# A change to a kernel

A Trainium2 kernel in raw Bass. Each change is traced through the code before it is run; then its result is given, and at the end why.

## The inputs

From the reference program:

~~~python
kernel_name = 'mk_macaron_d1_jaxref_r8_b66e17'
~~~

The reference program's inputs, by name, type and shape:

~~~text
L0_attn_x: float32 [4, 512, 128]
L0_attn_ln1_g: float32 [128]
L0_attn_ln1_b: float32 [128]
L0_attn_wq: float32 [128, 128]
L0_attn_wk: float32 [128, 128]
L0_attn_wv: float32 [128, 128]
L0_attn_wo: float32 [128, 128]
L0_attn_ln2_g: float32 [128]
L0_attn_ln2_b: float32 [128]
L0_attn_w1: float32 [128, 512]
L0_attn_w2: float32 [512, 128]
L0_ffn_router_W: float32 [128, 8]
L0_ffn_router_b: float32 [8]
L0_ffn_W1: float32 [8, 128, 512]
L0_ffn_b1: float32 [8, 512]
L0_ffn_W2: float32 [8, 512, 128]
L0_ffn_b2: float32 [8, 128]
~~~

## The kernel

This version passes the check below. Parts that the changes do not touch are left out, as marked.

~~~python
import numpy as np
import concourse.bass as bass
from concourse import mybir
from contextlib import ExitStack
P = 128
D = 128
B = 4
S = 512
TOK = B * S
T = TOK // P
GT = S // P
NG = T // GT
NE = 8
F = 512
FC = F // P
H = 16
DH = D // H
# ... lines 18 to 29 stand in the diff
QBASE = 2.0 ** 23
W1_AT, B1_AT, B2_AT, W2_AT, EW = 0, F, F + FC, F + FC + D, F + FC + D + FC * D
CW = W2_AT
def bc(ap, shape):
    return ap.broadcast_to(list(shape))
def macaron_kernel(nc, x_d, g1_d, b1_d, wq_d, wk_d, wv_d, wo_d, g2_d, b2_d, w1_d, w2_d,
                   rw_d, rb_d, ew1_d, eb1_d, ew2_d, eb2_d, out_d):
    f32, bf16, f16 = mybir.dt.float32, mybir.dt.bfloat16, mybir.dt.float16
    i16, i32, u32 = mybir.dt.int16, mybir.dt.int32, mybir.dt.uint32
    ALU, ACT, AX = mybir.AluOpType, mybir.ActivationFunctionType, mybir.AxisListType.X
    x_v = x_d.rearrange("b (t p) d -> p (b t) d", p=P)
    out_v = out_d.rearrange("b (t p) d -> p (b t) d", p=P)
    xn_scr = nc.dram_tensor("xn_scratch", [TOK, D], f32, kind="Internal").ap()
# ... lines 43 to 48 stand in the diff
            return ctx.enter_context(nc.sbuf_tensor(name, shape, dt))
        def sem(name):
            return ctx.enter_context(nc.semaphore(name))
# ... lines 52 to 54 left out
        stat = sb("stat", [P, GT, 6])
        mv = sb("mv", [P, T, 2])
# ... lines 57 to 60 left out
        wq = sb("wq", [D, D])
        wkv = sb("wkv", [D, 2 * D])
        wo = sb("wo", [D, D])
        w1 = sb("w1", [D, F])
        w2 = sb("w2", [P, FC, D])
        rw = sb("rw", [D, NE])
        rwc = sb("rwc", [D, NE])
        avg = sb("avg", [P, P])
        rb = sb("rb", [P, NE])
        gb = sb("gb", [D, 4])
# ... lines 71 to 73 left out
        ones_bf = sb("ones_bf", [P, P], bf16)
        before = sb("before", [P, P], bf16)
# ... lines 76 to 78 left out
        ltE = sb("ltE", [P, NE, NE])
        rowid = sb("rowid", [P, P], f16)
        tileid = sb("tileid", [P, NT])
# ... lines 82 to 87 stand in the diff
        ex = sb("ex", [P, T, NE])
        key = sb("key", [P, T, NE])
        kmax = sb("kmax", [P, T])
        oh = sb("oh", [P, T, NE], bf16)
        psum_e = sb("psum_e", [P, T])
        gate = sb("gate", [P, T])
# ... lines 94 to 99 left out
        eidf = sb("eidf", [P, NT])
        eid = sb("eid", [P, NT], i32)
        v3 = sb("v3", [P, T, NE])
        pos = sb("pos", [P, T])
        qf = sb("qf", [P, T])
# ... lines 105 to 111 stand in the diff
        Xg = sb("Xg", [P, UNROLL, D])
        ewc_own = sb("ewc_own", [P, UNROLL, CW])
        xT = sb("xT", [D, RING, P])
        hT = sb("hT", [P, RING, F])
        ysb = sb("ysb", [P, NT, D])
        Yg = xnT
# ... lines 118 to 136 left out
        bank = [ctx.enter_context(nc.psum_tensor(f"bank{i}", [P, 512], f32)) for i in range(8)]
        x_in = [sem(f"x_in{g}") for g in range(NG)]
        rw_in = sem("rw_in")
        eb_in = sem("eb_in")
        w_in = sem("w_in")
        ew_in = sem("ew_in")
        const_ready = sem("const_ready")
        pool_chain = sem("pool_chain")
        dve_chain = sem("dve_chain")
# ... lines 146 to 149 left out
        stats_ready = sem("stats_ready")
# ... lines 151 to 159 left out
        ex_ready = sem("ex_ready")
        oh_ready = sem("oh_ready")
# ... lines 162 to 168 stand in the diff
        dst_ready = sem("dst_ready")
        g_in = [sem(f"g_in{u}") for u in range(UNROLL)]
        ewc_in = [sem(f"ewc_in{u}") for u in range(UNROLL)]
        xg_T = sem("xg_T")
        xT_ready = sem("xT_ready")
        h_ps = sem("h_ps")
        hT_ready = sem("hT_ready")
# ... lines 176 to 181 stand in the diff
        h1_half_ready = sem("h1_half_ready")
        h1T_ps = sem("h1T_ps")
# ... lines 184 to 215 left out
        PICKS = [[(0, 2), (2, 2)], [(g, 1) for g in range(NG)]]
        def picks(m, g=NG - 1):
            return m * len(PICKS[0]) + 1 + [first + n > g for first, n in PICKS[m]].index(True)
        LN = [(kind, b) for kind in ("m0", "a", "l", "m1") for b in range(B)]
        LN_AT = {k: i + 1 for i, k in enumerate(LN)}
        def uses(ahead):
            return len(range(ahead, NT, UNROLL))
        class Tile:
# ... lines 224 to 229 stand in the diff
                eng.wait_ge(xn_by_act, before + g + 1)
            else:
                eng.wait_ge(xn_ready, m * NG - before + g + 1 - LAST_BY_ACT[m])
# ... lines 233 to 238 left out
        def _(sp):
            for g in range(NG):
                sp.dma_start(x[:, g * GT:(g + 1) * GT, :], x_v[:, g * GT:(g + 1) * GT, :]).then_inc(x_in[g], 16)
            sp.dma_start(rw[:, :], rw_d).then_inc(rw_in, 16)
            sp.dma_start(rb[:, :], rb_d.unsqueeze(0).broadcast_to([P, NE])).then_inc(rw_in, 16)
            sp.dma_start(eb1r[:, :], eb1_d.rearrange("e (c p) -> (e c) p", p=P)).then_inc(eb_in, 16)
            sp.dma_start(ew[:, :, B2_AT:W2_AT], eb2_d.unsqueeze(0).broadcast_to([P, NE, D])).then_inc(ew_in, 16)
# ... lines 246 to 282 stand in the diff
                else:
                    sp.wait_ge(out_ready, n + 1)
                sp.dma_start(out_v[:, g * GT:(g + 1) * GT, :], x[:, g * GT:(g + 1) * GT, :]).then_inc(out_done, 16)
            sp.wait_ge(out_done, 16 * NG)
        @block.gpsimd
        def _(pool):
            chain = [0]
            def link(ins):
                chain[0] += 1
                ins.then_inc(pool_chain, 1)
                pool.wait_ge(pool_chain, chain[0])
            g = nc.gpsimd
            g.memset(ident[:, :], 0.0).then_inc(pool_chain, 1)
            g.memset(ones_bf[:, :], 1.0).then_inc(pool_chain, 1)
            g.memset(bmask[:, :, :], 1.0).then_inc(pool_chain, 1)
            g.memset(hmask[:, :], 1.0).then_inc(pool_chain, 1)
# ... lines 299 to 305 stand in the diff
                            pattern=[[-1, P]], channel_multiplier=1).then_inc(const_ready, 1)
            g.iota(prefer[:, :], [[-1, NE]], base=NE, channel_multiplier=0,
                   allow_small_or_imprecise_dtypes=True).then_inc(const_ready, 1)
            g.affine_select(out=before[:, :], in_=before[:, :], compare_op=ALU.is_gt, fill=0.0, base=0,
                            pattern=[[1, P]], channel_multiplier=-1).then_inc(const_ready, 1)
            g.affine_select(out=ltE[:, :, :], in_=ltE[:, :, :], compare_op=ALU.is_gt, fill=0.0, base=0,
                            pattern=[[1, NE], [-1, NE]], channel_multiplier=0).then_inc(const_ready, 1)
            def normaliser(at):
                kind, n = LN[at]
                pool.wait_ge(stats_ready, at + 1)
                a, ts = at % 2, slice(n * GT, (n + 1) * GT)
                v = mv[:, ts, 1:2]
                g.tensor_scalar(vin[:, a, :, 0:1], v, 1.0, EPS, ALU.mult, ALU.add).then_inc(pool_chain, 1)
                chain[0] += 1
                if kind == "l" or kind == "m0" and n < LAST_BY_ACT[0] or kind == "m1" and n < LAST_BY_ACT[1]:
                    g.tensor_scalar(nmean[:, a, :, :], mv[:, ts, 0:1], -1.0, None, ALU.mult).then_inc(pool_chain, 1)
                    chain[0] += 1
                    pool.wait_ge(pool_chain, chain[0])
                    link(g.tensor_tensor(out=rstd[:, ts, 0:1], in0=vin[:, a, :, 0:1], in1=mhalf[:, :, 0:1], op=ALU.pow))
                    g.tensor_tensor(out=shift[:, ts, 0:1], in0=rstd[:, ts, 0:1], in1=nmean[:, a, :, :],
                                    op=ALU.mult).then_inc(rstd_ready, 1)
                    return
                if kind != "a":
                    pool.wait_ge(pool_chain, chain[0])
# ... lines 330 to 332 left out
                g.tensor_scalar(vin[:, a, :, 1:2], v, 1.0 + EPS, EPS * EPS, ALU.mult, ALU.add).then_inc(pool_chain, 1)
                g.tensor_scalar(nmean[:, a, :, :], mv[:, ts, 0:1], -1.0, None, ALU.mult).then_inc(pool_chain, 1)
                chain[0] += 2
                pool.wait_ge(pool_chain, chain[0])
                for f, done in ((1, rstd_ready), (0, rstd0_ready)):
                    link(g.tensor_tensor(out=rstd[:, ts, f:f + 1], in0=vin[:, a, :, f:f + 1], in1=mhalf[:, :, f:f + 1],
                                         op=ALU.pow))
                    g.tensor_tensor(out=shift[:, ts, f:f + 1], in0=rstd[:, ts, f:f + 1], in1=nmean[:, a, :, :],
                                    op=ALU.mult).then_inc(done, 1)
            pool.wait_ge(const_ready, 2)
            for at in range(NG):
                normaliser(at)
            g.iota(rowid[:, :], [[1, P]], base=0, channel_multiplier=0,
                   allow_small_or_imprecise_dtypes=True).then_inc(const_ready, 1)
            g.iota(tileid[:, :], [[1, NT]], base=0, channel_multiplier=0,
                   allow_small_or_imprecise_dtypes=True).then_inc(const_ready, 1)
            link(g.iota(token1[:, :], [[P, T]], base=1, channel_multiplier=1,
# ... lines 350 to 355 stand in the diff
                g.affine_select(out=m_, in_=m_, compare_op=ALU.is_ge, fill=0.0, base=DH - 1,
                                pattern=[[-s_, n_] for s_, n_ in pat], channel_multiplier=-1).then_inc(const_ready, 1)
            g.memset(gelu_bias[:, :], -0.1 * HALF).then_inc(const_ready, 1)
            g.memset(vx[:, :, :, D:D + 1], 1.0).then_inc(ones_ready, 1)
            def move_rows(m):
                def gather(k):
                    if k >= UNROLL:
                        pool.wait_ge(xg_T, m * NT + k - UNROLL + 1)
                    g.indirect_dma_start(out=Xg[:, k % UNROLL, :], out_offset=None, in_=xn_scr,
                                         in_offset=bass.IndirectOffsetOnAxis(ap=srcu[:, k:k + 1], axis=0)
                                         ).then_inc(g_in[k % UNROLL], 16)
                def scatter(k):
# ... lines 368 to 387 stand in the diff
                g.tensor_tensor(out=x[:, ts, :], in0=Yg[:, ts, :], in1=x[:, ts, :], op=ALU.add).then_inc(done, 1)
            def residuals(b):
                pool.wait_ge(h2_ready, b + 1)
# ... lines 391 to 400 stand in the diff
                if b + 1 < B:
                    residuals(b + 1)
                normaliser(LN_AT["m1", b] - 1)
            move_rows(1)
            combine(1, POOL_GROUP, out_by_pool)
        @block.scalar
        def _(act):
            A = nc.scalar.activation
            def take_xn(m, g):
                act.wait_ge(xnT_ps, m * NG + g + 1)
                A(xnT[:, g * GT:(g + 1) * GT, :], bank[xn_bank(m, g)][:, :], ACT.Copy).then_inc(xnT_ready, 1)
            def exponentials(m):
                act.wait_ge(lg_ready, picks(m))
                A(ex[:, :, :], lg[:, :, :], ACT.Exp).then_inc(ex_ready, 1)
            def experts(m):
                for k in range(NT):
                    t = Tile(k)
                    act.wait_ge(h_ps, m * NT + 1 + t.k)
                    for c in range(FC):
                        last = A(hT[:, t.slot, c * P:(c + 1) * P], bank[2 + t.parity][:, c * P:(c + 1) * P],
                                 ACT.Relu, bias=ewc[t.ahead][:, B1_AT + c:B1_AT + c + 1])
                    last.then_inc(hT_ready, 1)
            def renormalise(m, g):
                act.wait_ge(rstd_ready, LN_AT[f"m{m}", g])
                for t in range(g * GT, (g + 1) * GT):
                    last = A(xn[:, t, :], x[:, t, :], ACT.Identity, scale=rstd[:, t, 0:1], bias=shift[:, t, 0:1])
# ... lines 427 to 436 left out
            for g in range(LAST_BY_ACT[0]):
                store_xn(g)
# ... lines 439 to 444 stand in the diff
            def norm1(b):
                act.wait_ge(h1T_ps, b + 1)
                A(h1T[:, b % 2, :], bank[0][:, :], ACT.Identity, scale=gb[:, 0:1], bias=gb[:, 1:2]
                  ).then_inc(h1T_ready, 1)
            def normal1(b):
                act.wait_ge(rstd_ready, LN_AT["a", b])
                for t in range(b * GT, (b + 1) * GT if b else GT // 2):
                    last = A(h1[:, b % 2, t % GT, :], x[:, t, :], ACT.Identity, scale=rstd[:, t, 1:2], bias=shift[:, t, 1:2])
                last.then_inc(h1_ready, 1)
            def attention_input(b):
                act.wait_ge(rstd0_ready, b + 1)
                for t in range(b * GT, (b + 1) * GT):
                    last = A(xi[:, t, :], x[:, t, :], ACT.Identity, scale=rstd[:, t, 0:1], bias=shift[:, t, 0:1])
                last.then_inc(xi_ready, 1)
            def take_kv(b):
                s = b % 2
                act.wait_ge(k_ps, b + 1)
                A(ek[:, s, :, :], bank[3][:, :].rearrange("p (t d) -> p t d", d=D), ACT.Exp)
                A(rk[:, s, :, :], bank[3][:, :].rearrange("p (t d) -> p t d", d=D), ACT.Relu).then_inc(k_out, 1)
                act.wait_ge(v_ps, b + 1)
                A(vx[:, s, :, 0:D], bank[4][:, :].rearrange("p (t d) -> p t d", d=D), ACT.Copy).then_inc(v_out, 1)
            def take_q(b):
# ... lines 467 to 469 left out
                A(rq[:, s, :], bank[2][:, :], ACT.Relu).then_inc(q_out, 1)
            def normal2(b):
                act.wait_ge(rstd_ready, LN_AT["l", b])
# ... lines 473 to 490 left out
            for b in range(B):
# ... lines 492 to 503 left out
                A(attT[:, b % 2, :], bank[1][:, :], ACT.Copy).then_inc(attT_ready, 1)
# ... lines 505 to 528 left out
        def _(pe):
            mm = nc.tensor.matmul
            def keep_warm(n):
                for _ in range(n):
                    mm(bank[2][:, :], ones_bf[:, :], bc(ones_bf[:, :].unsqueeze(1), [P, 4, P]), start=True, stop=True)
            pe.wait_ge(const_ready, 2)
            keep_warm(WARM_START // 2)
            def turn_xn(m, g):
# ... lines 537 to 540 left out
                if g >= 2 - m:
                    pe.wait_ge(xnT_ready, m * NG + g - 1 + m)
# ... lines 543 to 546 left out
            def logits(m, g):
                pe.wait_ge(xnT_ready, m * NG + g + 1)
# ... lines 549 to 551 left out
                at = 0 if m else g % 2 * GT
                for j in range(GT):
                    last = mm(bank[logits_bank(m, g)][:, (at + j) * NE:(at + j + 1) * NE], xnT[:, g * GT + j, :], rwc[:, :], start=True, stop=True)
                last.then_inc(logits_ps, 1)
            def ranks(m):
# ... lines 557 to 581 stand in the diff
                    pe.wait_ge(g_in[t.ahead], 16 * (m * uses(t.ahead) + 1 + t.round))
                    nc.tensor.transpose(bank[t.parity][:, 0:P], Xg[:, t.ahead, :], ident[:, :]).then_inc(xg_T, 1)
                def up(k):
# ... lines 585 to 587 left out
                    for c in range(FC):
                        last = mm(bank[2 + t.parity][:, c * P:(c + 1) * P], ewc[t.ahead][:, c * P:(c + 1) * P],
                                  xT[:, t.slot, :], start=True, stop=True)
                    last.then_inc(h_ps, 1)
                def down(k):
                    t = Tile(k)
                    pe.wait_ge(hT_ready, m * NT + 1 + t.k)
                    if k + 1 == NT:
                        pe.wait_ge(y_ready, m * NT + t.k - 1)
                    for c in range(FC):
                        last = mm(bank[4 + t.parity][:, 0:D], hT[:, t.slot, c * P:(c + 1) * P],
                                  ew[:, bass.ds(e[k], 1), W2_AT + c * D:W2_AT + (c + 1) * D].squeeze(1), start=c == 0, stop=c == FC - 1)
# ... lines 600 to 612 left out
            mm(bank[4][:, 0:NE], avg[:, :], rw[:, :], start=True, stop=True).then_inc(rwmean_ps, 1)
            for g in range(NG):
                keep_warm(2)
                if g + 2 < NG:
                    turn_xn(0, g + 2)
                logits(0, g)
            pe.wait_ge(eb_in, 16)
# ... lines 620 to 640 stand in the diff
            keep_warm(WARM_STEP // 2)
            def turn1(b):
                pe.wait_ge(h1_ready, b + 1)
# ... lines 644 to 648 left out
            def keys_values(b):
# ... lines 650 to 652 left out
                for bk, at, done in ((3, 0, k_ps), (4, D, v_ps)):
                    for j in range(GT):
                        last = mm(bank[bk][:, j * D:(j + 1) * D], h1T[:, b % 2, j * P:(j + 1) * P],
                                  wkv[:, at:at + D], start=True, stop=True)
                    last.then_inc(done, 1)
            def queries(b):
                if b >= 1:
                    pe.wait_ge(q_out, b)
                mm(bank[2][:, :], wq[:, :], h1T[:, b % 2, :], start=True, stop=True).then_inc(q_ps, 1)
# ... lines 662 to 757 left out
        def _(dve):
            chain = [0]
            v = nc.vector
            def link(ins):
                chain[0] += 1
                ins.then_inc(dve_chain, 1)
                dve.wait_ge(dve_chain, chain[0])
            def later(ins):
                chain[0] += 1
                ins.then_inc(dve_chain, 1)
                return chain[0]
            def statistics(kind, n, src):
# ... lines 770 to 774 left out
                last.then_inc(stats_ready, 1)
                dve.wait_ge(stats_ready, LN_AT[kind, n])
# ... lines 777 to 782 left out
            def pick(m, g, n=1):
                ts, nt = slice(g * GT, (g + n) * GT), n * GT
                dve.wait_ge(logits_ps, m * NG + g + n)
                dve.wait_ge(rstd_ready, LN_AT[f"m{m}", g + n - 1])
                link(v.tensor_tensor(out=lg[:, ts, :],
                                     in0=bank[logits_bank(m, g)][:, 0:nt * NE].rearrange("p (t e) -> p t e", e=NE),
                                     in1=bc(rstd[:, ts, 0:1], [P, nt, NE]), op=ALU.mult))
                link(v.tensor_tensor(out=lg[:, ts, :], in0=lg[:, ts, :],
                                     in1=bc(rb[:, :].unsqueeze(1), [P, nt, NE]), op=ALU.add))
                link(v.tensor_reduce(lmax[:, ts], lg[:, ts, :], AX, ALU.max))
                v.tensor_tensor(out=lg[:, ts, :], in0=lg[:, ts, :], in1=bc(lmax[:, ts].unsqueeze(2), [P, nt, NE]),
                                op=ALU.subtract).then_inc(lg_ready, 1)
                dve.wait_ge(lg_ready, picks(m, g))
                if m == 0 and g == 0:
                    dve.wait_ge(const_ready, 3)
                link(v.scalar_tensor_tensor(out=key[:, ts, :], in0=lg[:, ts, :], scalar=0.0,
                                            in1=bc(prefer[:, :].unsqueeze(1), [P, nt, NE]),
                                            op0=ALU.is_ge, op1=ALU.mult))
                link(v.tensor_reduce(kmax[:, ts], key[:, ts, :], AX, ALU.max))
                v.tensor_tensor(out=oh[:, ts, :], in0=key[:, ts, :], in1=bc(kmax[:, ts].unsqueeze(2), [P, nt, NE]),
                                op=ALU.is_equal).then_inc(oh_ready, 1)
            def gates(m):
                dve.wait_ge(ex_ready, m + 1)
# ... lines 806 to 817 stand in the diff
                link(v.tensor_tensor(out=cm[:, :, :], in0=bc(cnt[:, :].unsqueeze(1), [P, NE, NE]), in1=ltE[:, :, :],
                                     op=ALU.mult))
                link(v.tensor_reduce(sx[:, :], cm[:, :, :], AX, ALU.add))
                send_done = later(v.tensor_tensor(out=send[:, :], in0=sx[:, :], in1=cnt[:, :], op=ALU.add))
                v3_done = later(v.scalar_tensor_tensor(
                    out=v3[:, :, :], in0=bc(sx[:, :].unsqueeze(1), [P, T, NE]), scalar=float(P),
                    in1=R[:, 0:T * NE].rearrange("p (t e) -> p t e", e=NE), op0=ALU.mult, op1=ALU.add))
                dve.wait_ge(dve_chain, send_done)
                ek_done = later(v.tensor_tensor(out=ek_c[:, :, :], in0=bc(tileid[:, :].unsqueeze(2), [P, NT, NE]),
                                                in1=bc(send[:, :].unsqueeze(1), [P, NT, NE]), op=ALU.is_ge))
                dve.wait_ge(dve_chain, v3_done)
                v3_done = later(v.tensor_tensor(out=v3[:, :, :], in0=v3[:, :, :], in1=oh[:, :, :], op=ALU.mult))
                dve.wait_ge(dve_chain, ek_done)
                eid_done = later(v.tensor_reduce(eidf[:, :], ek_c[:, :, :], AX, ALU.add))
                dve.wait_ge(dve_chain, v3_done)
                pos_done = later(v.tensor_reduce(pos[:, :], v3[:, :, :], AX, ALU.add))
                dve.wait_ge(dve_chain, eid_done)
                v.tensor_scalar(eid[:, :], eidf[:, :], NE - 1.0, None, ALU.min).then_inc(eid_ready, 1)
                dve.wait_ge(dve_chain, pos_done)
                link(v.tensor_scalar(qf[:, :], pos[:, :], 1.0 / P, -0.498046875, ALU.mult, ALU.add))
                link(v.tensor_scalar(qf[:, :], qf[:, :], MAGIC, MAGIC, ALU.add, ALU.subtract))
                link(v.scalar_tensor_tensor(out=rf[:, :], in0=qf[:, :], scalar=-float(P), in1=pos[:, :],
# ... lines 840 to 855 stand in the diff
                    dve.wait_ge(xg_T, m * NT + 1 + t.k)
                    v.tensor_copy(xT[:, t.slot, :], bank[t.parity][:, 0:P]).then_inc(xT_ready, 1)
                def take_y(k):
                    t = Tile(k)
                    dve.wait_ge(y_ps, m * NT + 1 + t.k)
                    v.tensor_tensor(out=ysb[:, t.k, :], in0=bank[4 + t.parity][:, 0:D],
                                    in1=ewc[t.ahead][:, B2_AT:W2_AT], op=ALU.add).then_inc(y_ready, 1)
                take_x(0)
                take_x(1)
                for k in range(NT):
# ... lines 866 to 873 stand in the diff
                return last
            def begin0(g):
                dve.wait_ge(x_in[g], 16)
                statistics("m0", g, x)
            def renormalise(m, g):
                dve.wait_ge(rstd_ready, LN_AT[f"m{m}", g])
# ... lines 880 to 883 left out
            v.tensor_tensor(out=rwc[:, :], in0=rw[:, :], in1=bank[4][:, 0:NE], op=ALU.subtract).then_inc(rwc_ready, 1)
# ... lines 885 to 891 left out
            v.tensor_copy(ew[:, :, B1_AT:B2_AT], bank[7][:, 0:NE * FC].rearrange("p (e c) -> p e c", c=FC)
                          ).then_inc(ebias_ready, 1)
# ... lines 894 to 903 stand in the diff
            def phi_k(b):
                s = b % 2
# ... lines 906 to 909 left out
                dve.wait_ge(q_out, b + 1)
                phi(phiq[:, s, :], eq[:, s, :], rq[:, s, :], phiq_ready)
# ... lines 912 to 918 stand in the diff
                v.tensor_scalar(KVm[:, s, D:D + H], hmask[:, :], bank[5][:, D:D + 1], None, ALU.mult
                                ).then_inc(KVm_ready, 1)
            def divide(b):
# ... lines 922 to 924 left out
                for j in range(2):
                    last = v.tensor_scalar(den[:, s, 2 * j:2 * j + 2, :], nd[j][:, :, D:D + H], 1e-6, None, ALU.add)
                link(last)
                link(v.reciprocal(rden[:, s, :, :], den[:, s, :, :]))
                for j in range(2):
                    ts = slice(2 * j, 2 * j + 2)
                    last = v.tensor_tensor(
                        out=att[:, s, ts, :].rearrange("p t (h e) -> p t h e", e=DH),
                        in0=nd[j][:, :, 0:D].rearrange("p t (h e) -> p t h e", e=DH),
                        in1=bc(rden[:, s, ts, :].unsqueeze(3), [P, 2, H, DH]), op=ALU.mult)
# ... lines 935 to 957 left out
            dve.wait_ge(rstd_ready, LN_AT["a", 0])
# ... lines 959 to 980 left out
            for b in range(B):
# ... lines 982 to 987 left out
                v.tensor_tensor(out=x[:, b * GT:(b + 1) * GT, :],
                                in0=bank[6 + b % 2][:, :].rearrange("p (t d) -> p t d", d=D),
                                in1=xi[:, b * GT:(b + 1) * GT, :], op=ALU.add).then_inc(x3_ready, 1)
# ... lines 991 to 997 left out
            for g in range(NG):
                if g != POOL_GROUP:
                    combine(1, g).then_inc(out_ready, 1)
# ... lines 1001 to 1022 left out
~~~

## The check

Each version is built for the chip and then run in the instruction-level simulator with its race detector on. The run must end, and the outputs must be finite and agree with the reference within bounds. A version can fail by a data race, a semaphore race, a deadlock, NaN or inf, wrong values, a read of memory that it has not written, or a refusal by the build. The simulator fills memory that was never written with NaN and refuses most reads of bytes that still belong to an earlier tile.

## Change 1, to the kernel above

~~~diff
--- before.py
+++ after.py
@@ -18,12 +18,20 @@
 LEVELS = 256
 HALF = LEVELS // 2
 NT = (TOK + NE * (P - 1)) // P
+HALVES = 2
+HT = T // HALVES
+HGT = NG // HALVES
+NV = HALVES * NE
+TPE = TOK // P
+EARLY = (TOK // HALVES + NE * (P - 1)) // P
+CODES = NE * TPE + NT
 UNROLL = 8
 RING = 4
 FIRST = 2
 AHEAD = UNROLL + 2
 LAST_BY_ACT = (2, 3)
 POOL_GROUP = 1
+BEGIN0 = NT - 3
 WARM_START, WARM_FRONT, WARM_ROUTE, WARM_GATHER, WARM_STEP, WARM_TAIL = 14, 6, 16, 14, 6, 10
 EPS = 1e-5
 MAGIC = 1.5 * 2.0 ** 23
@@ -43,6 +51,8 @@
     y_scr = nc.dram_tensor("y_scratch", [TOK + NT * P, D], f32, kind="Internal").ap()
     xn_scr_v = xn_scr.rearrange("(t p) d -> p t d", p=P)
     y_scr_v = y_scr[0:TOK, :].rearrange("(t p) d -> p t d", p=P)
+    slot_scr = nc.dram_tensor("slot_scratch", [CODES * P, D], f32, kind="Internal").ap()
+    slot_scr_v = slot_scr.rearrange("(c p) d -> c p d", p=P)
     ctx = ExitStack()
     with ctx:
         def sb(name, shape, dt=f32):
@@ -82,6 +92,11 @@
         token1 = sb("token1", [P, T])
         padrow = sb("padrow", [P, NT])
         mhalf = sb("mhalf", [P, GT, 2])
+        ecap = sb("ecap", [P, NE])
+        sel_end = sb("sel_end", [NV, HALVES, NE])
+        sel_step = sb("sel_step", [NV, NV])
+        add_step = sb("add_step", [NV, 2])
+        ones_v = sb("ones_v", [NV, P])
         xnT = sb("xnT", [D, T, P])
         lg = sb("lg", [P, T, NE])
         lmax = sb("lmax", [P, T])
@@ -105,7 +120,13 @@
         rf = sb("rf", [P, T])
         empty = sb("empty", [P, NT])
         inq = sb("inq", [P, T, NT], f16)
-        inqt = sb("inqt", [P, T, NT], f16)
+        csb = sb("csb", [P, NV])
+        tcol = sb("tcol", [NV, 1])
+        steps = sb("steps", [NV, 2])
+        inv = sb("inv", [NV, NT])
+        code = sb("code", [P, NT])
+        codei = sb("codei", [P, NT], i32)
+        posu = sb("posu", [P, T], u32)
         inr = sb("inr", [P, T, P], f16)
         srcu = sb("srcu", [P, NT], u32)
         dstu = sb("dstu", [P, NT], u32)
@@ -162,7 +183,14 @@
         rank_ps = sem("rank_ps")
         eid_ready = sem("eid_ready")
         inq_ready = sem("inq_ready")
-        inqt_ready = sem("inqt_ready")
+        csb_ready = sem("csb_ready")
+        counts_ps = sem("counts_ps")
+        tcol_ready = sem("tcol_ready")
+        steps_ps = sem("steps_ps")
+        inv_ready = sem("inv_ready")
+        code_ps = sem("code_ps")
+        code_ready = sem("code_ready")
+        posu_ready = sem("posu_ready")
         inr_ready = sem("inr_ready")
         src_ps = sem("src_ps")
         src_ready = sem("src_ready")
@@ -176,6 +204,9 @@
         y_ps = sem("y_ps")
         y_ready = sem("y_ready")
         y_scattered = sem("y_scattered")
+        y_stored = [sem(f"y_stored{h}") for h in range(HALVES)]
+        w2_in = sem("w2_in")
+        yb_in = [sem(f"yb_in{g}") for g in range(NG)]
         yg_in = [sem(f"yg_in{g}") for g in range(NG)]
         combined = sem("combined")
         h1_ready = sem("h1_ready")
@@ -224,6 +255,8 @@
             def __init__(self, k):
                 self.k, self.parity, self.slot = k, k % 2, k % RING
                 self.ahead, self.round = k % UNROLL, k // UNROLL
+        def load_list(eng, table, most):
+            return nc.values_load_multi_w_load_instructions(table[0:1, 0:NT], [eng.engine], min_val=0, max_val=most)[1]
         def wait_xn(eng, m, g):
             before = sum(LAST_BY_ACT[:m])
             if g < LAST_BY_ACT[m]:
@@ -246,37 +279,48 @@
             sp.dma_start(ew[:, :, W1_AT:W1_AT + F], ew1_d.rearrange("e p f -> p e f")).then_inc(ew_in, 16)
             for e in range(NE):
                 sp.dma_start(ew[:, e, W2_AT:EW].rearrange("p (c d) -> p c d", d=D),
-                             ew2_d[e, :, :].rearrange("(c p) d -> p c d", p=P)).then_inc(ew_in, 16)
-            for dst, src in ((wq[:, :], wq_d), (wkv[:, 0:D], wk_d), (wkv[:, D:2 * D], wv_d), (wo[:, :], wo_d),
-                             (w1[:, :], w1_d), (w2[:, :, :], w2_d.rearrange("(c p) d -> p c d", p=P))):
-                sp.dma_start(dst, src).then_inc(w_in, 16)
-            for j, v in enumerate((g1_d, b1_d, g2_d, b2_d)):
-                sp.dma_start(gb[:, j:j + 1], v.rearrange("(d a) -> d a", a=1)).then_inc(w_in, 16)
+                             ew2_d[e, :, :].rearrange("(c p) d -> p c d", p=P)).then_inc(w2_in, 16)
+            attention_weights = [(wq[:, :], wq_d), (wkv[:, 0:D], wk_d), (wkv[:, D:2 * D], wv_d), (wo[:, :], wo_d),
+                             (w1[:, :], w1_d), (w2[:, :, :], w2_d.rearrange("(c p) d -> p c d", p=P))]
+            attention_weights += [(gb[:, j:j + 1], v.rearrange("(d a) -> d a", a=1))
+                                  for j, v in enumerate((g1_d, b1_d, g2_d, b2_d))]
             for m in range(2):
                 for g in range(NG if m else 0):
                     wait_xn(sp, m, g)
                     sp.dma_start(xn_scr_v[:, g * GT:(g + 1) * GT, :],
                                  xn[:, g * GT:(g + 1) * GT, :]).then_inc(xn_stored, 16)
-                def expert(t):
-                    return sp.value_load(eid[0:1, t.k:t.k + 1], min_val=0, max_val=NE - 1)
                 def load_weights(t, e):
                     sp.dma_start(ewc[t.ahead], ew[:, bass.ds(e, 1), 0:CW].squeeze(1)).then_inc(ewc_in[t.ahead], 16)
+                def store_slots(k):
+                    sp.dma_start(slot_scr_v[bass.ds(codes[k], 1), :, :].squeeze(0), ysb[:, k, :]
+                                 ).then_inc(y_stored[k >= EARLY], 16)
                 sp.wait_ge(eid_ready, m + 1)
+                experts = load_list(sp, eid, NE - 1)
                 if m == 0:
-                    sp.wait_ge(ew_in, 16 * (2 + NE))
+                    sp.wait_ge(ew_in, 16 * 2)
                     sp.wait_ge(ebias_ready, 1)
                 for k in range(NT):
                     t = Tile(k)
-                    e = expert(t)
                     if k == FIRST:
+                        if m == 0:
+                            codes = load_list(sp, codei, CODES - 1)
                         sp.wait_ge(src_ready, m + 1)
                     if k >= UNROLL:
                         sp.wait_ge(y_ready, m * NT + 1 + k - UNROLL)
-                    load_weights(t, e)
-                sp.wait_ge(y_scattered, 16 * NT * (m + 1))
-                for g in range(NG):
-                    sp.dma_start(Yg[:, g * GT:(g + 1) * GT, :],
-                                 y_scr_v[:, g * GT:(g + 1) * GT, :]).then_inc(yg_in[g], 16)
+                        if m == 0:
+                            store_slots(k - UNROLL)
+                    load_weights(t, experts[k])
+                    if m == 0 and 0 <= k - UNROLL < len(attention_weights):
+                        sp.dma_start(*attention_weights[k - UNROLL]).then_inc(w_in, 16)
+                if m == 0:
+                    for k in range(NT - UNROLL, NT):
+                        sp.wait_ge(y_ready, 1 + k)
+                        store_slots(k)
+                else:
+                    sp.wait_ge(y_scattered, 16 * NT)
+                    for g in range(NG):
+                        sp.dma_start(Yg[:, g * GT:(g + 1) * GT, :],
+                                     y_scr_v[:, g * GT:(g + 1) * GT, :]).then_inc(yg_in[g], 16)
             for n, g in enumerate([g for g in range(NG) if g != POOL_GROUP] + [POOL_GROUP]):
                 if g == POOL_GROUP:
                     sp.wait_ge(out_by_pool, 1)
@@ -299,7 +343,12 @@
             g.memset(ltE[:, :, :], 1.0).then_inc(pool_chain, 1)
             g.memset(before[:, :], 1.0).then_inc(pool_chain, 1)
             g.memset(avg[:, :], 1.0 / D).then_inc(pool_chain, 1)
-            chain[0] += 7
+            g.memset(sel_end[:, :, :], 1.0).then_inc(pool_chain, 1)
+            g.memset(sel_step[:, :], 0.0).then_inc(pool_chain, 1)
+            g.memset(add_step[:, 0:1], 0.0).then_inc(pool_chain, 1)
+            g.memset(add_step[:, 1:2], float(TPE)).then_inc(pool_chain, 1)
+            g.memset(ones_v[:, :], 1.0).then_inc(pool_chain, 1)
+            chain[0] += 12
             g.memset(mhalf[:, :, :], -0.5).then_inc(const_ready, 1)
             pool.wait_ge(pool_chain, chain[0])
             g.affine_select(out=ident[:, :], in_=ident[:, :], compare_op=ALU.not_equal, fill=1.0, base=0,
@@ -350,6 +399,19 @@
                    allow_small_or_imprecise_dtypes=True))
             g.iota(padrow[:, :], [[P, NT]], base=TOK + 1, channel_multiplier=1,
                    allow_small_or_imprecise_dtypes=True).then_inc(const_ready, 1)
+            g.iota(ecap[:, :], [[TOK, NE]], base=0, channel_multiplier=0,
+                   allow_small_or_imprecise_dtypes=True).then_inc(const_ready, 1)
+            link(g.affine_select(out=sel_end[:, :, :], in_=sel_end[:, :, :], compare_op=ALU.is_ge, fill=0.0, base=0,
+                                 pattern=[[NE, HALVES], [1, NE]], channel_multiplier=-1))
+            g.affine_select(out=sel_end[:, :, :], in_=sel_end[:, :, :], compare_op=ALU.is_gt, fill=0.0, base=NV,
+                            pattern=[[-NV, HALVES], [-1, NE]], channel_multiplier=1).then_inc(const_ready, 1)
+            link(g.affine_select(out=sel_step[:, :], in_=sel_step[:, :], compare_op=ALU.not_equal, fill=-1.0, base=0,
+                                 pattern=[[-1, NV]], channel_multiplier=1))
+            g.affine_select(out=sel_step[:, :], in_=sel_step[:, :], compare_op=ALU.not_equal, fill=1.0, base=NE - 1,
+                            pattern=[[-1, NV]], channel_multiplier=1).then_inc(const_ready, 1)
+            g.affine_select(out=add_step[:, 1:2], in_=add_step[:, 1:2], compare_op=ALU.not_equal,
+                            fill=-float(TPE * (NE - 1)), base=-(NE - 1), pattern=[[0, 1]], channel_multiplier=1
+                            ).then_inc(const_ready, 1)
             for m_, pat in ((bmask[:, :, :], [[-DH, H], [0, DH]]), (hmask[:, :], [[-DH, H]])):
                 link(g.affine_select(out=m_, in_=m_, compare_op=ALU.is_ge, fill=0.0, base=0,
                                      pattern=pat, channel_multiplier=1))
@@ -368,20 +430,33 @@
                     pool.wait_ge(y_ready, m * NT + k + 1)
                     g.indirect_dma_start(out=y_scr, out_offset=bass.IndirectOffsetOnAxis(ap=dstu[:, k:k + 1], axis=0),
                                          in_=ysb[:, k, :], in_offset=None).then_inc(y_scattered, 16)
-                pool.wait_ge(inq_ready, m + 1)
-                g.tensor_tensor(out=inqt[:, :, :], in0=inq[:, :, :], in1=bc(token1[:, :].unsqueeze(2), [P, T, NT]),
-                                op=ALU.mult).then_inc(inqt_ready, 1)
+                if m == 0:
+                    pool.wait_ge(code_ready, 1)
+                    g.tensor_copy(codei[:, :], code[:, :]).then_inc(pool_chain, 1)
+                    chain[0] += 1
+                    link(g.tensor_scalar(eidf[:, :], code[:, :], 1.0 / TPE, 0.5 / TPE - 0.5, ALU.mult, ALU.add))
+                    link(g.tensor_scalar(eidf[:, :], eidf[:, :], MAGIC, MAGIC, ALU.add, ALU.subtract))
+                    g.tensor_scalar(eid[:, :], eidf[:, :], NE - 1.0, None, ALU.min).then_inc(eid_ready, 1)
                 pool.wait_ge(xn_stored, 16 * NG * (m + 1))
                 pool.wait_ge(src_ready, m + 1)
+                if m == 0:
+                    for k in range(NT):
+                        gather(k)
+                    return
                 for k in range(AHEAD):
                     gather(k)
-                pool.wait_ge(dst_ready, m + 1)
+                pool.wait_ge(dst_ready, 1)
                 for k in range(NT):
                     scatter(k)
                     if k + AHEAD < NT:
                         gather(k + AHEAD)
+            def bring_back(group):
+                for t in range(group * GT, (group + 1) * GT):
+                    g.indirect_dma_start(out=Yg[:, t, :], out_offset=None, in_=slot_scr,
+                                         in_offset=bass.IndirectOffsetOnAxis(ap=posu[:, t:t + 1], axis=0)
+                                         ).then_inc(yb_in[group], 16)
             def combine(m, group, done):
-                pool.wait_ge(yg_in[group], 16 * (m + 1))
+                pool.wait_ge(yg_in[group] if m else yb_in[group], 16 if m else 16 * GT)
                 ts = slice(group * GT, (group + 1) * GT)
                 link(g.tensor_tensor(out=Yg[:, ts, :], in0=Yg[:, ts, :], in1=bc(gate[:, ts].unsqueeze(2), [P, GT, D]),
                                      op=ALU.mult))
@@ -391,10 +466,17 @@
                 g.tensor_tensor(out=xi[:, b * GT:(b + 1) * GT, :], in0=xi[:, b * GT:(b + 1) * GT, :],
                                 in1=x[:, b * GT:(b + 1) * GT, :], op=ALU.add).then_inc(res_ready, 1)
             move_rows(0)
+            pool.wait_ge(posu_ready, 1)
+            pool.wait_ge(y_stored[0], 16 * EARLY)
+            for group in range(HGT):
+                bring_back(group)
             for at in range(NG, NG + 2 * B):
-                if at == NG + 2:
-                    combine(0, 2, combined)
-                    combine(0, 3, combined)
+                if at == NG + HGT:
+                    pool.wait_ge(y_stored[1], 16 * (NT - EARLY))
+                    for group in range(HGT, NG):
+                        bring_back(group)
+                    for group in range(HGT, NG):
+                        combine(0, group, combined)
                 normaliser(at)
             residuals(0)
             for b in range(B):
@@ -439,6 +521,9 @@
             exponentials(0)
             for g in range(LAST_BY_ACT[0], NG):
                 store_xn(g)
+            act.wait_ge(rank_ps, 1)
+            A(csb[:, 0:NE], bank[3][:, (T + 1) * NE:(T + 2) * NE], ACT.Copy)
+            A(csb[:, NE:NV], bank[3][:, T * NE:(T + 1) * NE], ACT.Copy).then_inc(csb_ready, 1)
             experts(0)
             act.wait_ge(w_in, 16 * 10)
             act.wait_ge(ones_ready, 1)
@@ -557,25 +642,36 @@
                 R = bank[3]
                 pe.wait_ge(oh_ready, picks(m))
                 pe.wait_ge(const_ready, 4)
+                def blocks(t):
+                    return T - t + (t < HT)
                 def spread(t):
-                    n = T - t
-                    return bc(oh[:, t, :].unsqueeze(1), [P, n, NE])
-                mm(R[:, NE:(T + 1) * NE], ones_bf[:, :], spread(0), start=True, stop=False, skip_group_check=True)
+                    return bc(oh[:, t, :].unsqueeze(1), [P, blocks(t), NE])
+                mm(R[:, NE:(1 + blocks(0)) * NE], ones_bf[:, :], spread(0), start=True, stop=False, skip_group_check=True)
                 mm(R[:, 0:NE], before[:, :], oh[:, 0, :], start=False, stop=False, skip_group_check=True)
                 mm(R[:, NE:T * NE], before[:, :], oh[:, 1:T, :], start=False, stop=False, skip_group_check=True)
                 for t in range(1, T):
-                    last = mm(R[:, (t + 1) * NE:(T + 1) * NE], ones_bf[:, :], spread(t),
+                    last = mm(R[:, (t + 1) * NE:(t + 1 + blocks(t)) * NE], ones_bf[:, :], spread(t),
                               start=False, stop=t == T - 1, skip_group_check=True)
                 last.then_inc(rank_ps, 1)
+            def tile_list():
+                pe.wait_ge(csb_ready, 1)
+                mm(bank[5][0:NV, 0:1], csb[:, :], avg[:, 0:1], start=True, stop=True).then_inc(counts_ps, 1)
+                keep_warm(1)
+                pe.wait_ge(tcol_ready, 1)
+                mm(bank[5][0:NV, 2:3], sel_end[:, :, :].rearrange("v h e -> v (h e)"), tcol[:, :], start=True, stop=True)
+                mm(bank[5][0:NV, 3:4], sel_step[:, :], tcol[:, :], start=True, stop=True).then_inc(steps_ps, 1)
+                keep_warm(2)
+                pe.wait_ge(inv_ready, 1)
+                mm(bank[6][:, 0:NT], ones_v[0:NV - 1, :], inv[0:NV - 1, :], start=True, stop=True).then_inc(code_ps, 1)
             def sources(m):
-                pe.wait_ge(inqt_ready, m + 1)
+                pe.wait_ge(inq_ready, m + 1)
                 for t in range(T):
                     pe.wait_ge(inr_ready, m * T + t + 1)
-                    last = mm(bank[4][:, 0:NT], inr[:, t, :], inqt[:, t, :], start=t == 0, stop=t == T - 1)
+                    last = mm(bank[4][:, 0:NT], inr[:, t, :], inq[:, t, :], start=t == 0, stop=t == T - 1)
                 last.then_inc(src_ps, 1)
             def load_experts(m):
                 pe.wait_ge(eid_ready, m + 1)
-                return [pe.value_load(eid[0:1, k:k + 1], min_val=0, max_val=NE - 1) for k in range(NT)]
+                return load_list(pe, eid, NE - 1)
             def experts(m, e):
                 def turn(k):
                     t = Tile(k)
@@ -620,21 +716,16 @@
             nc.tensor.transpose(bank[7][:, 0:NE * FC], eb1r[:, :], ident[0:NE * FC, 0:NE * FC]).then_inc(eb1_T, 1)
             keep_warm(8)
             ranks(0)
-            keep_warm(WARM_ROUTE)
+            keep_warm(2)
+            tile_list()
+            keep_warm(WARM_ROUTE // 2)
             sources(0)
             e = load_experts(0)
             keep_warm(WARM_GATHER // 2)
+            pe.wait_ge(w2_in, 16 * NE)
             experts(0, e)
             pe.wait_ge(w_in, 16 * 10)
-            keep_warm(WARM_STEP)
-            pe.wait_ge(y_ready, NT)
-            keep_warm(WARM_STEP)
-            pe.wait_ge(y_scattered, 16 * NT)
-            keep_warm(WARM_STEP)
-            pe.wait_ge(yg_in[0], 16)
-            keep_warm(WARM_STEP)
-            pe.wait_ge(yg_in[NG - 1], 16)
-            keep_warm(WARM_STEP)
+            keep_warm(WARM_STEP // 2)
             pe.wait_ge(stats_ready, LN_AT["a", 0])
             keep_warm(WARM_STEP)
             pe.wait_ge(rstd_ready, LN_AT["a", 0])
@@ -806,12 +897,53 @@
                 link(v.tensor_reduce(psum_e[:, :], ex[:, :, :], AX, ALU.add))
                 link(v.reciprocal(gate[:, :], psum_e[:, :]))
                 link(v.tensor_scalar(gate[:, :], gate[:, :], 0.5, None, ALU.mult))
+            def row_hits(tiles):
+                for t in tiles:
+                    v.tensor_scalar(inr[:, t, :], rowid[:, :], rf[:, t:t + 1], token1[:, t:t + 1],
+                                    ALU.is_equal, ALU.mult).then_inc(inr_ready, 1)
+            def list_sources(m):
+                dve.wait_ge(src_ps, m + 1)
+                v.tensor_scalar(srcu[:, :], bank[4][:, 0:NT], 1.0, 0.0, ALU.subtract, ALU.max).then_inc(src_ready, 1)
+            def route0(R):
+                link(v.tensor_tensor(out=v3[:, :, :], in0=R[:, 0:T * NE].rearrange("p (t e) -> p t e", e=NE),
+                                     in1=bc(ecap[:, :].unsqueeze(1), [P, T, NE]), op=ALU.add))
+                v3_done = later(v.tensor_tensor(out=v3[:, :, :], in0=v3[:, :, :], in1=oh[:, :, :], op=ALU.mult))
+                dve.wait_ge(counts_ps, 1)
+                link(v.tensor_scalar(tcol[:, :], bank[5][0:NV, 0:1], 1.0 / P, (P - 1.0) / P - 0.498046875,
+                                     ALU.mult, ALU.add))
+                v.tensor_scalar(tcol[:, :], tcol[:, :], MAGIC, MAGIC, ALU.add, ALU.subtract).then_inc(tcol_ready, 1)
+                dve.wait_ge(dve_chain, v3_done)
+                link(v.tensor_reduce(pos[:, :], v3[:, :, :], AX, ALU.add))
+                link(v.tensor_scalar(qf[:, :], pos[:, :], 1.0 / P, -0.498046875, ALU.mult, ALU.add))
+                dve.wait_ge(steps_ps, 1)
+                steps_done = later(v.tensor_tensor(out=steps[:, :], in0=bank[5][0:NV, 2:4], in1=add_step[:, :], op=ALU.add))
+                qf_done = later(v.tensor_scalar(qf[:, :], qf[:, :], MAGIC, MAGIC, ALU.add, ALU.subtract))
+                dve.wait_ge(dve_chain, steps_done)
+                v.tensor_scalar(inv[:, :], tileid[0:NV, :], steps[:, 0:1], steps[:, 1:2], ALU.is_ge, ALU.mult
+                                ).then_inc(inv_ready, 1)
+                dve.wait_ge(dve_chain, qf_done)
+                link(v.scalar_tensor_tensor(out=rf[:, :], in0=qf[:, :], scalar=-float(P), in1=pos[:, :],
+                                            op0=ALU.mult, op1=ALU.add))
+                row_hits(range(2))
+                dve.wait_ge(code_ps, 1)
+                v.tensor_tensor(out=code[:, :], in0=bank[6][:, 0:NT], in1=tileid[:, :], op=ALU.add
+                                ).then_inc(code_ready, 1)
+                dve.wait_ge(code_ready, 1)
+                v.tensor_tensor(out=inq[:, :, :], in0=bc(code[:, :].unsqueeze(1), [P, T, NT]),
+                                in1=bc(qf[:, :].unsqueeze(2), [P, T, NT]), op=ALU.is_equal).then_inc(inq_ready, 1)
+                row_hits(range(2, T))
+                list_sources(0)
+                v.tensor_copy(posu[:, :], pos[:, :]).then_inc(posu_ready, 1)
+                gates(0)
             def route(m):
                 dve.wait_ge(oh_ready, picks(m))
                 dve.wait_ge(rank_ps, m + 1)
                 if m == 0:
-                    dve.wait_ge(const_ready, 8)
+                    dve.wait_ge(const_ready, 12)
                 R = bank[3]
+                if m == 0:
+                    route0(R)
+                    return
                 link(v.tensor_scalar(ncnt[:, :], R[:, T * NE:(T + 1) * NE], 1.0 / P, (P - 1.0) / P - 0.498046875,
                                      ALU.mult, ALU.add))
                 link(v.tensor_scalar(cnt[:, :], ncnt[:, :], MAGIC, MAGIC, ALU.add, ALU.subtract))
@@ -840,16 +972,13 @@
                                             op0=ALU.mult, op1=ALU.add))
                 v.tensor_tensor(out=inq[:, :, :], in0=bc(tileid[:, :].unsqueeze(1), [P, T, NT]),
                                 in1=bc(qf[:, :].unsqueeze(2), [P, T, NT]), op=ALU.is_equal).then_inc(inq_ready, 1)
-                for t in range(T):
-                    v.tensor_scalar(inr[:, t, :], rowid[:, :], rf[:, t:t + 1], None, ALU.is_equal).then_inc(inr_ready, 1)
-                dve.wait_ge(src_ps, m + 1)
-                M = bank[4][:, 0:NT]
-                v.tensor_scalar(srcu[:, :], M, 1.0, 0.0, ALU.subtract, ALU.max).then_inc(src_ready, 1)
-                link(v.scalar_tensor_tensor(out=empty[:, :], in0=M, scalar=0.0, in1=padrow[:, :],
+                row_hits(range(T))
+                list_sources(1)
+                link(v.scalar_tensor_tensor(out=empty[:, :], in0=bank[4][:, 0:NT], scalar=0.0, in1=padrow[:, :],
                                             op0=ALU.is_equal, op1=ALU.mult))
-                v.scalar_tensor_tensor(out=dstu[:, :], in0=M, scalar=1.0, in1=empty[:, :],
+                v.scalar_tensor_tensor(out=dstu[:, :], in0=bank[4][:, 0:NT], scalar=1.0, in1=empty[:, :],
                                        op0=ALU.subtract, op1=ALU.add).then_inc(dst_ready, 1)
-                gates(m)
+                gates(1)
             def experts(m):
                 def take_x(k):
                     t = Tile(k)
@@ -866,8 +995,25 @@
                     if k + 2 < NT:
                         take_x(k + 2)
                     take_y(k)
+                    if m == 0 and k >= BEGIN0:
+                        begin_first(k - BEGIN0)
+            combine_done = {}
+            def begin_first(j):
+                if j == 0:
+                    dve.wait_ge(yb_in[0], 16 * GT)
+                if j < GT:
+                    combine_done[j] = later(v.scalar_tensor_tensor(out=x[:, j, :], in0=Yg[:, j, :], scalar=gate[:, j:j + 1],
+                                                                   in1=x[:, j, :], op0=ALU.mult, op1=ALU.add))
+                if j >= 1:
+                    dve.wait_ge(dve_chain, combine_done[j - 1])
+                    stat_done = later(v.bn_stats(stat[:, j - 1, :], x[:, j - 1, :]))
+                if j == GT:
+                    dve.wait_ge(dve_chain, stat_done)
+                    for t in range(GT):
+                        last = v.bn_aggr(mv[:, t, :], stat[:, t, :])
+                    last.then_inc(stats_ready, 1)
             def combine(m, g):
-                dve.wait_ge(yg_in[g], 16 * (m + 1))
+                dve.wait_ge(yg_in[g] if m else yb_in[g], 16 if m else 16 * GT)
                 for t in range(g * GT, (g + 1) * GT):
                     last = v.scalar_tensor_tensor(out=x[:, t, :], in0=Yg[:, t, :], scalar=gate[:, t:t + 1],
                                                   in1=x[:, t, :], op0=ALU.mult, op1=ALU.add)
@@ -894,10 +1040,15 @@
             route(0)
             experts(0)
             def begin(b):
-                if b < 2:
+                if b == 0:
+                    for j in range(NT - BEGIN0, GT + 1):
+                        begin_first(j)
+                    dve.wait_ge(stats_ready, LN_AT["a", 0])
+                    return
+                if b < HGT:
                     link(combine(0, b))
                 else:
-                    dve.wait_ge(combined, b - 1)
+                    dve.wait_ge(combined, b - HGT + 1)
                 statistics("a", b, x)
             def phi(dst, e, r, done):
                 v.scalar_tensor_tensor(out=dst, in0=e, scalar=1.0, in1=r, op0=ALU.min, op1=ALU.add).then_inc(done, 1)
@@ -912,7 +1063,7 @@
             def mask_kv(b):
                 s = b % 2
                 if b == 0:
-                    dve.wait_ge(const_ready, 11)
+                    dve.wait_ge(const_ready, 15)
                 dve.wait_ge(kvsum_ps, b + 1)
                 v.tensor_tensor(out=KVm[:, s, 0:D], in0=bank[5][:, 0:D], in1=bmask[:, :, :].rearrange("p h e -> p (h e)"),
                                 op=ALU.mult)
~~~

### Trace

1. Hunks in order.
- Constants: T=16, GT=NG=4, NE=8, NT=3064//128=23, HT=8, HGT=2, NV=16, TPE=16, EARLY=2040//128=15, CODES=151, BEGIN0=20.
- DRAM `slot_scr`, 151·128 rows.
- Small SBUF tables (`ecap`, `sel_*`, `csb`, `inv`, `code`, `posu`); `inqt` goes.
- Semaphores for csb/counts/tcol/steps/inv/code/posu, `y_stored`, `w2_in`, `yb_in`.
- SP: `w2_in`, later attention weights, slot stores, no m=0 y reload.
- Pool: constants, `eid` and `codei` from `code`, `bring_back`.
- ACT: reads bank 3 into `csb`.
- PE: one more rank block, `tile_list` on banks 5 and 6.
- DVE: `route0`, `row_hits`, `begin_first`, threshold 15.

2. Does the longer `ranks` stay inside its bank? `blocks(0)`=17 covers blocks 1..17, ending at column 144. t=1 covers 2..17; t=7 has 10 blocks, 8..17; t=8 has 8, 9..16; t=15 has block 16. Block 17 is therefore the first-half count and block 16 the total. Only the first matmul has start=True; block 0 afterwards finds clear bits and overwrites. The accumulation is right.

3. `csb` holds first-half counts in 0..7 and totals in 8..15. The matmul against `avg[:, 0:1]`=1/128 sums 128 equal rows, giving the count on partition v. `tcol` is then the ceiling of count/128. `tcol_ready` follows the linked PSUM read, so PE's next write to bank 5 is ordered after it. Columns 2 and 3 with start=True clear bits, not data, and neither accumulates further.

4. `sel_end`: the first select keeps v <= 8h+e. The second keeps 16+v-16h-e > 0, which is always true for h=0 and means v>e for h=1. Column (1,e) thus sums first-half tiles of experts above e and total tiles up to e: exactly the end of the second-half segment e. `sel_step` has -1 on the diagonal and +1 at j=v+7. For j<7 the step is 16-tcol[j]; at j=7 it is -112-tcol[7]+tcol[0]; at j=8+e it is 16-total[e]+first[e+1]. Each equals the needed jump. Omitting v=15 lets the surplus run on from 112+total[7], at most about 134, under 151 and unique. The code arithmetic closes.

5. `pos`=rank+2048e, so `qf`=16e+rank//128 matches `code`, and `rf` is the row. `inr` now holds token1 times the hit, at most 2048, which f16 represents exactly; `inq` is 0/1. Each matched product gives the token number plus one. Both pointer scalars are fp32. `eidf` is code/16-15/32, rounded: fractions lie within ±0.469, so it floors, and `min` caps the surplus. Values agree.

6. Do constant counts hold? mhalf 1, ident 2, prefer 3, before 4, ltE 5, rowid 6, tileid 7, padrow 8, ecap 9, sel_end 10, sel_step 11, add_step 12, bmask 13, hmask 14, gelu_bias 15. The waits of 12 and 15 fit. There are 12 memsets on `pool_chain`: seven plus five. PE reads `sel_end` after `tcol_ready`, whose producer waited for 12. `ones_v` is covered by the chain wait. Any wait for `gelu_bias` in left-out lines cannot be checked.

7. ACT and DVE both start reading bank 3 after `rank_ps`: ACT for blocks 16 and 17, DVE's first `v3` add for columns 0..127. Nothing orders them. The Trainium skill's PSUM page counts even two reads of one bank and quadrant by different engines as a collision on silicon. No bytes are written by either, so an ordinary memory-race test finds no conflict; whether this simulator models bank reads against reads is not shown. This remains a real risk. PE reuses bank 3 only after `csb_ready` and `inq_ready`, so writes are ordered.

8. Could ACT block before `csb`? It first waits for xn groups 2 and 3. `route(0)` is directly followed by `experts(0)`, whose gathers need all xn stored; the DVE normalisation therefore has to precede `route(0)`. The chain csb, counts, tcol, steps, inv, code runs one way. PE then waits for sources and `eid_ready`; Pool sends that after `code_ready`, with `codei` inside the linked count.

9. SP loop: k=0,1 load weights; k=2 reads `codes` and waits `src_ready`; k=8 waits y_ready 1, stores slot 0, reloads ewc slot 0 and sends weight 0. k=17 sends weight 9, completing w_in 160. k=22 waits y_ready 15 and stores slot 14. The tail stores 15..22. `y_stored[0]` reaches 240 and `y_stored[1]` 128, as Pool waits. `ew_in` totals 32, and PE waits for `w2_in` 128 before reading the second weights. SP loads three lists of 23 registers; the builder's register limit is not shown.

10. Does `begin_first(0)` inside experts deadlock? At k=20 DVE has completed take_y(0..20) and waits for yb_in[0] 64. SP needs only y_ready 15 for store 14. Pool's last gather needs xg_T 15, then it waits y_stored[0] 240 and issues the gathers. None needs y_ready 22. k=20,21,22 run j=0,1,2; `begin(0)` runs j=3,4. The x writes precede bn_stats through `combine_done`, and the aggregate raises stats_ready to 5. The cycle does not exist.

11. Can early `bring_back` read unwritten rows? Groups 0 and 1 are tokens 0..1023. Their tiles are the h=0 segments, at most 15 in number, all with k<15. Later stores in flight go to other codes. Groups 2 and 3 wait for y_stored[1]. `Yg` overlays `xnT`, whose PE reads precede `oh_ready`. Pool's read of `gate` in `combine(0, 2)` follows stats_ready 5, after `gates(0)`. `combined` gives 1 and 2 for b=2,3.

12. Module 1: only it scatters now, so y_scattered 16·23, dst_ready 1 and yg_in 16 are right in the printed lines. The left-out PE tail could carry old totals, or left-out views could overlay `ysb`, now still being stored as attention begins; neither can be judged. PE's removed waits only paced `keep_warm`; its next wait is stats_ready 5, behind all y evacuations.

13. Weighing: the values, counts and DRAM ordering all close. The riskiest new access is the early gather from `slot_scr`, closed by `pool.wait_ge(y_stored[0], 16 * EARLY)`. Residual doubts, in order met, are SP registers, concurrent reads of bank 3, and stale totals in unseen lines. A pass is the likelier forecast.

Verdict before the run: it passes the check (chance of passing: 69 in 100).

### Result

The version failed with a data race.

~~~text
PsumBankConflict: PSUM bank conflict (core 0): Activation READ(bank3) and the earlier DVE READ(bank3) both use PSUM bank 3, partitions 0-31, and nothing orders them: the earlier instruction is DVE instruction #57 and engine Activation is only synchronized with DVE instructions through #55.
Prior Instruction I-5062 : DVE TensorTensor wait:S[const_ready]>=12 out=[dt.float32@v3_set:[[128, 128], [1, 128]]] in=[dt.float32@bank3_set:[[512, 128], [1, 128]], dt.float32@ecap_set:[[8, 128], [0, 16], [1, 8]]] op=AluOpType.add  update:S[dve_chain]++1
Current Instruction I-1749 : ACT Activation wait:S[rank_ps]>=1 out=[dt.float32@csb_set:[[16, 128], [1, 8]]] in=[dt.float32@bank3_set+136:[[512, 128], [1, 8]], 0, 1, 0] func=ActivationFunctionType.Copy 
~~~

## Trying a fix

Step 7 found this. DVE #57 is the `v3` add; ACT's I-1749 is the first `csb` copy, and ACT is synchronized with DVE only through #55. Having DVE wait for `csb_ready` before that add orders it after both copies, without lengthening the path to `counts_ps`.

~~~diff
--- before.py
+++ after.py
@@ -906,4 +906,5 @@
                 v.tensor_scalar(srcu[:, :], bank[4][:, 0:NT], 1.0, 0.0, ALU.subtract, ALU.max).then_inc(src_ready, 1)
             def route0(R):
+                dve.wait_ge(csb_ready, 1)
                 link(v.tensor_tensor(out=v3[:, :, :], in0=R[:, 0:T * NE].rearrange("p (t e) -> p t e", e=NE),
                                      in1=bc(ecap[:, :].unsqueeze(1), [P, T, NE]), op=ALU.add))
~~~

`csb_ready` is raised by the second of ACT's two in-order copies, so every DVE read of bank 3 in `route0` follows both. No new cycle arises: DVE already waits there for `counts_ps`, which PE signals only after `csb_ready`, and DVE signals no other engine in between. No count or space changes. What remains is a fault that this stop hid: left-out PE totals, views over `ysb`, register limits, or how the early gathers from `slot_scr` are checked. Chance of passing: 77 in 100.

The patched version passed the check.

The pass confirms that the bank 3 conflict is gone and that no later fault stops the check; the patched version was not run on a chip. The patch cures the fault: `dve.wait_ge(csb_ready, 1)` puts both ACT copies before the first read in `route0`. It gives up the overlap of those copies with the `v3` add and the multiply behind it.

## Why change 1 failed

The deciding rule stands in the message and on the Trainium skill's PSUM page: two engines may not access one bank and quadrant together, reads included. Before the change, DVE alone read bank 3 after `rank_ps` in the printed lines, until ACT's expert reads behind `h_ps`.

The chip would be harmed where the reads overlap: that page measured ScalarE and VectorE reads of disjoint columns ending in status 1004, mostly with wrong data. This kernel on a chip: not run.

The trace in hindsight. Step 7 found the exact pair and rightly called it "a real risk", but played it down with "No bytes are written by either, so an ordinary memory-race test finds no conflict". That weighed the pair by bytes, though the step left open whether the simulator models bank reads, and the page it cited counts reads against reads. The printed waits completed the case before any run.

The false step is 13: it named the early gather from `slot_scr` the riskiest new access, ranked the unordered same-bank reads as a residual doubt, and forecast a pass.

The SP register doubt of steps 9 and 13 did not come about: the failing version, with its third list `codes`, was built and reached the simulator. The doubts of step 12 about left-out lines did not show either: the patched version passed with those lines as they were.

To carry over. When a change gives a second engine a read of a PSUM bank that another engine also accesses, look for an edge that orders the two accesses. Disjoint columns and the absence of a write do not excuse the pair within one bank and quadrant.
